# A change to a kernel

A Trainium2 kernel in raw Bass. Each change is traced through the code before it is run; then its result is given, and at the end why.

## The inputs

From the reference program:

~~~python
kernel_name = 'mk_macaron_d1_jaxref_r8_190ac3'
~~~

The reference program's inputs, by name, type and shape:

~~~text
L0_attn_queries: float32 [16, 256, 128]
L0_attn_keys: float32 [1, 512, 128]
L0_attn_values: float32 [1, 512, 128]
L0_attn_Wq_w: float32 [128, 128]
L0_attn_Wq_b: float32 [128]
L0_attn_Wk_w: float32 [128, 128]
L0_attn_Wk_b: float32 [128]
L0_attn_Wv_w: float32 [128, 128]
L0_attn_Wv_b: float32 [128]
L0_ffn_ln_scale: float32 [128]
L0_ffn_ln_bias: float32 [128]
L0_ffn_gate_w: float32 [8, 128]
L0_ffn_Wg: float32 [8, 128, 256]
L0_ffn_Wu: float32 [8, 128, 256]
L0_ffn_Wd: float32 [8, 256, 128]
L0_ffn_sWg: float32 [128, 256]
L0_ffn_sWu: float32 [128, 256]
L0_ffn_sWd: float32 [256, 128]
~~~

## The kernel

This version passes the check below. Parts that the changes do not touch are left out, as marked.

~~~python
from contextlib import ExitStack
import numpy as np
import concourse.bass as bass
from concourse import mybir
F32 = mybir.dt.float32
F32R = mybir.dt.float32r
ALU = mybir.AluOpType
ACT = mybir.ActivationFunctionType
AX = mybir.AxisListType
P = 128
NB, S, H = 16, 256, 128
KEYS, NH, DH = 512, 16, 8
NE, TOPK, INTER = 8, 2, 256
LN_EPS, TOPK_EPS = 1e-5, 1e-5
GT = 4
GTOK = GT * P
NG = NB * S // GTOK
EXP = NE + 1
STEPS = 2 * EXP
KB = KEYS // P
HI, HJ = 4, 4
WCOLS = 2 * INTER + 2 * H
LAG = 3
PRE = 6
RAW = 3
QROWS = 96
LN_VAR = 7
RT, RT_SILU = 27, 7
RING_KINDS = ("S", "PROJ", "YT", "MT")
IN_C, IN_K = 7 * 16, 8 * 16
POOL_SETS = 8
PLACED = 16 * 8
RECIPS = 3
def build(nc, d):
    with ExitStack() as ctx:
        def sb(name, shape, dt=F32):
            return ctx.enter_context(nc.sbuf_tensor(name, shape, dt))
        def sem(name):
            return ctx.enter_context(nc.semaphore(name))
        psum = ctx.enter_context(nc.psum_tensor("psum", [P, 8, 512], F32))
        x = sb("x", [P, NG, GTOK])
        ident = sb("ident", [P, P])
        w_hi = sb("w_hi", [P, EXP, WCOLS], F32R)
        w_lo = sb("w_lo", [P, EXP, WCOLS], F32R)
        k_stack = sb("k_stack", [P, HI, HJ, KEYS], F32R)
        v_pad = sb("v_pad", [P, KB, HI, HJ, 32])
        minus_half = sb("minus_half", [P, GT])
        mean = sb("mean", [P, GT])
# ... lines 49 to 55 left out
        zT = sb("zT", [P, GTOK])
        staging = sb("staging", [P, RAW * WCOLS])
# ... lines 58 to 96 left out
        yT_hi, yT_lo = zT_hi[:, 0, :], zT_lo[:, 0, :]
# ... lines 98 to 104 left out
        acc_a, acc_b, num, den = (staging[:, n * GTOK:(n + 1) * GTOK] for n in range(4))
        rden = out_T[:]
# ... lines 107 to 109 left out
        gates_scaled, ones_set, pool_set, sel_set = sem("gates_scaled"), sem("ones_set"), sem("pool_set"), sem("sel_set")
# ... lines 111 to 127 left out
        y_rounded, y_split, y_added = sem("y_rounded"), sem("y_split"), sem("y_added")
        max_hi, max_lo = sem("max_hi"), sem("max_lo")
        av_done, acc_copied = sem("av_done"), sem("acc_copied")
        num_placed, den_placed = sem("num_placed"), sem("den_placed")
        recip_done, att_done, x_attended = sem("recip_done"), sem("att_done"), sem("x_attended")
        stored = sem("stored")
        G_BANK, U_BANK, BC_BANK, OUT_BANK, Z_BANK, R_BANK = (0, 1), (2, 3), 4, 5, 6, 7
        S_BANK, A_BANK, B_BANK, M_BANK = (0, 2), 4, 5, (6, 7)
        KP_BANK, VP_BANK, GS_BANK = (0, 1, 2, 3), 4, 5
        def bank(b, rows=P):
            return psum[0:rows, b, :]
        def of_group(buf, g):
            return buf[:, bass.ds(g, 1), :].rearrange("p a n -> p (a n)")
        block = ctx.enter_context(nc.Block())
        def ffn_windows(eng, window):
            window(0, 0, PRE, False)
            with eng.Fori(0, NG - 1) as g:
                window(g, PRE, PRE + STEPS, False)
            window(NG - 1, PRE, STEPS, True)
        def group_step(g, k):
            return (g + 1, k - STEPS) if k >= STEPS else (g, k)
        AT_STATS, AT_NORM, AT_STATS2, AT_TURN, AT_COPY, AT_SPLIT, AT_LOGITS = 6, 7, 8, 8, 9, 10, 10
        AT_ROUTE = {11: 0, 12: 1, 14: 2, 15: 3, 16: 4, 17: 5}
        AT_ROUTE_SILU, AT_ROUTE_TURN, AT_ROUTE_COPY = 13, 18, 19
        AT_OUT, AT_OUT_TURN, AT_UPDATE = STEPS + LAG, STEPS + LAG + 1, STEPS + LAG + 2
        def att_events(k, last):
            dg, r = divmod(k, HI * KB)
            i, kb = divmod(r, KB)
            u = HI * dg + i
            ahead = u + (2 if kb == KB - 1 else 1)
            def maxima(j):
                return [] if last and ahead >= HI else [("M", ahead, (kb + 1) % GT, j)]
            out = maxima(0) + [("S", u, kb, 0)] + maxima(1) + [("S", u, kb, 1)] + maxima(2) + [("AV", k - 1)] + maxima(3)
            if kb == (1 if i == HI - 2 else 0) and not (last and u + 2 >= HI):
                out += [("PROJ", u + 2)]
            r = k % (HI * KB)
            if not last:
                out += {6: [("LNS", dg + 1)], 7: [("LNN", dg + 1), ("YT", dg + 1, 0), ("YT", dg + 1, 1)]}.get(r, [])
            if kb == KB - 1 and not (last and u + 1 >= HI):
                out += [("MT", u + 1)]
            if kb == 0 and i in (0, 2):
                out += [("EVAC", 2 * dg + i // 2 - 1)]
            out += [("RECIP", dg - 1, r - 2)] if 2 <= r < 2 + RECIPS else [("POST", dg - 1)] if r == 2 + RECIPS else []
            return out
        def number(events, start):
            out = []
            for ev in events:
                out.append((*ev, start) if ev[0] in RING_KINDS else ev)
                start += ev[0] in RING_KINDS
            return out
        STEP0 = 6
        EARLY_USES = 4
        first_maxima = [("M", 0, qt, j) for qt in range(GT) for j in range(HJ)]
        beside = {6: [("LNS", 0), ("LNN", 0)], 8: [("YT", 0, 0), ("YT", 0, 1)], 10: [("PROJ", 0)], 12: [("PROJ", 1)]}
        beside.update({k: first_maxima[2 * (k - 13):2 * (k - 12)] for k in range(13, STEPS)})
        opening = first_maxima[2 * (STEPS - 13):] + [("MT", 0)] + [("M", 1, 0, j) for j in range(HJ)]
        opening += [e for k in range(STEP0) for e in att_events(k, False)
                    if not (e[0] in ("AV", "EVAC", "RECIP", "POST") and e[1] < 0)]
        RING0 = EARLY_USES + sum(e[0] in RING_KINDS for e in opening)
        opening = number(opening, EARLY_USES - RING0)
        uses = -RING0
        for k, events in beside.items():
            beside[k] = number(events, uses)
            uses += sum(e[0] in RING_KINDS for e in events)
        middle = number([e for k in range(STEP0, STEP0 + HI * KB) for e in att_events(k, False)], 0)
        RING = sum(e[0] in RING_KINDS for e in middle)
        final = [e for k in range(STEP0, HI * KB) for e in att_events(k, True)]
        for k, names in {11: ["stats"], 12: ["norm"], 13: ["stats2", "turn"], 14: ["copy", "split", "logits"], 15: ["route"]}.items():
            at = final.index(("AV", k - 1)) + 1
            final[at:at] = [("NEXT", name) for name in names]
        final = number(final + [("AV", HI * KB - 1), ("EVAC", 1)], 0)
        RING_END = sum(e[0] in RING_KINDS for e in final)
        assert RING % 2 == 0
        def ring_uses(events):
            mt, sc = {}, {}
            for ev in opening + (events if events is not opening else []):
                if ev[0] == "MT":
                    mt[ev[1]] = ev[-1]
                if ev[0] == "S" and ev[3] == 1:
                    sc[ev[1] * KB + ev[2]] = ev[-1]
            return mt, sc
        def ring_bank(use):
            if use < EARLY_USES - RING0:
                return (Z_BANK, R_BANK)[(RING0 + use) % 2]
            return S_BANK[(RING0 + use) % 2]
        def att_windows(eng, window):
            window(0, opening)
            with eng.Fori(0, NG - 1) as g:
                window(g, middle)
            window(NG - 1, final)
        @block.sync
        def _(sp):
            def load_x(g):
                sp.dma_start(x[:, g, :].rearrange("p (b n) -> p b n", b=2),
                             d["x"][2 * g:2 * g + 2].rearrange("b (p t) f -> p b (t f)", t=2)).then_inc(in_x[g], 16)
            def load_expert(e):
                if e >= RAW:
                    sp.wait_ge(w_split, e - RAW + 1)
                wg, wu, wd = (d["sWg"], d["sWu"], d["sWd"]) if e == 0 else (d["Wg"][e - 1], d["Wu"][e - 1], d["Wd"][e - 1])
                r = e % RAW
                sp.dma_start(w_raw[:, r, 0:INTER], wg).then_inc(in_w[r], 16)
                sp.dma_start(w_raw[:, r, INTER:2 * INTER], wu).then_inc(in_w[r], 16)
                sp.dma_start(w_raw[:, r, 2 * INTER:].rearrange("p (i n) -> p i n", i=2),
                             wd.rearrange("(i p) n -> p i n", i=2)).then_inc(in_w[r], 16)
            load_x(0)
            for to, of in ((ident[:], "c_ident"), (expert_ind[:], "c_expert"), (lower[:].rearrange("p e f -> p (e f)"), "c_lower"),
                           (head_ind[:], "c_head"), (gate_t[:], "gate_t"), (ln_scale[:], "ln_scale"), (ln_bias[:], "ln_bias")):
                sp.dma_start(to, d[of]).then_inc(in_c, 16)
            for e in range(EXP):
                load_expert(e)
                if e == RAW - 1:
                    load_x(1)
            for g in range(2, NG):
                load_x(g)
            half = 2 * DH
            def place(g):
                sp.wait_ge(att_done, g)
                for n, of in ((0, acc_a), (1, acc_b)):
                    sp.wait_ge(acc_copied, 2 * g + (n + 1))
                    for to, f0, done in ((den, half, den_placed), (num, 0, num_placed)):
                        for j in range(HJ):
                            sp.dma_start(to[32 * j + n * half:32 * j + (n + 1) * half, :],
                                         of[32 * j + f0:32 * j + f0 + half, :]).then_inc(done, 16)
            with sp.Fori(0, NG) as g:
                place(g)
            with sp.Fori(0, NG) as g:
                sp.wait_ge(x_updated, g + (NG + 1))
                for b in range(2):
                    sp.dma_start(d["out"][bass.ds(2 * g + b, 1)].rearrange("b (p t) f -> (b p) (t f)", t=2),
                                 x[:, bass.ds(g, 1), b * S:(b + 1) * S].rearrange("p a n -> p (a n)")).then_inc(stored, 16)
            sp.wait_ge(stored, 16 * NB)
        @block.tensor
        def _(pe):
            mm = nc.tensor.matmul
            def three(out, w, wl, m, ml, start, stop):
                mm(out, w, m, start=start, stop=False)
                mm(out, w, ml, start=False, stop=False)
                return mm(out, wl, m, start=False, stop=stop)
            def turn(out, in_):
                return nc.tensor.transpose(out, in_, ident[:])
            pe.wait_ge(in_c, IN_C)
            pe.wait_ge(ones_set, 1)
            pe.wait_ge(gates_scaled, 2)
            mm(psum[:, GS_BANK, 0:2 * NE], ones[:], gate_s[:].rearrange("p a e -> p (a e)"),
# ... lines 272 to 274 left out
                def prep_z(g):
                    pe.wait_ge(ln_done, g + 2 * groups + 1)
                    if not (isinstance(g, int) and g == 0):
                        pe.wait_ge(x_updated, g + groups - 1)
                    for t in range(GT):
                        last = turn(psum[:, Z_BANK, t * P:(t + 1) * P], z[:, t, :])
                    last.then_inc(z_turned, 1)
                def prep_logits(g):
                    pe.wait_ge(z_copied, g + groups + 1)
                    pe.wait_ge(route_copied, g + groups)
                    for t in range(GT):
                        last = mm(psum[:, R_BANK, t * NE:(t + 1) * NE], zT[:, t * P:(t + 1) * P], gate_s[:, 0, :],
                                  start=True, stop=True)
                    last.then_inc(logits_ready, 1)
                def turn_route(g):
                    pe.wait_ge(rt_step, g * RT + (groups * RT + RT))
                    for t in range(GT):
                        last = turn(psum[:, R_BANK, t * P:(t + 1) * P], route[:, t, :].bitcast(F32))
                    last.then_inc(route_turned, 1)
# ... lines 294 to 312 left out
                def down(g, s):
                    n = g * STEPS + (s + base)
                    e, i = divmod(s, 2)
                    pe.wait_ge(lo_ready, n + 1)
                    if s == 0:
                        pe.wait_ge(out_copied, g + groups)
                    if ph == 1 and isinstance(g, int) and g == 0 and s == 0:
                        pe.wait_ge(acc_copied, 2 * NG)
                    c = 2 * INTER + i * H
                    three(bank(OUT_BANK), w_hi[:, e, c:c + H], w_lo[:, e, c:c + H], h_hi[:, s % LAG, :],
                          h_lo[:, s % LAG, :], s == 0, s == STEPS - 1).then_inc(down_done, 1)
                def broadcast(g, s):
                    e = s // 2 - 1
                    if ph == 0 and e == 0:
                        pe.wait_ge(sel_set, 1)
                    if e == 0:
                        pe.wait_ge(route_copied, g + groups + 1)
                    pe.wait_ge(h_ready, g * (2 * NE) + (groups * 2 * NE + 2 * e))
                    mm(bank(BC_BANK), expert_sel[:, e, :], of_group(route_T, g % 2),
                       start=True, stop=True).then_inc(bc_ready, 1)
                def finish(g, last_group):
                    pe.wait_ge(out_copied, g + groups + 1)
                    if last_group:
                        pe.wait_ge(h_ready, (groups + NG) * 2 * NE)
                    else:
                        pe.wait_ge(z_copied, g + groups + 2)
                    for t in range(GT):
                        last = turn(psum[:, BC_BANK if last_group else Z_BANK, t * P:(t + 1) * P], out_T[:, t * P:(t + 1) * P])
                    last.then_inc(out_turned, 1)
# ... lines 342 to 368 left out
                def run():
                    if ph == 1:
                        pe.wait_ge(s_freed, RING * (NG - 1) + RING0 + RING_END)
                    ffn_windows(pe, window)
                return {"turn": lambda: prep_z(0), "logits": lambda: prep_logits(0), "run": run}
            first, second = ffn(0), ffn(1)
            def attend(g0, events):
                mt_use, s_use = ring_uses(events)
                def claim(use):
                    if use >= 2 - RING0:
                        pe.wait_ge(s_freed, g0 * RING + (RING0 + use - 1))
                    return ring_bank(use)
                for ev in events:
# ... lines 382 to 386 left out
                    if kind == "S":
# ... lines 388 to 392 left out
                        for j in (2 * jp, 2 * jp + 1):
                            last = mm(bank(b + j % 2), k_stack[:, i, j, kb * P:(kb + 1) * P], q_stack[:, i, :],
                                      start=True, stop=True)
                        last.then_inc(s_filled, 1)
                    elif kind == "M":
                        _, u, qt, j = ev
                        i = u % HI
# ... lines 400 to 402 left out
                        if r == 0:
                            pe.wait_ge(k_stacked, HJ)
                            pe.wait_ge(s_freed, EARLY_USES)
                        if r >= 2:
                            pe.wait_ge(m_freed, g0 * 64 + (r - 1))
                        mm(bank(M_BANK[j % 2]), q_stack[0:QROWS, i, qt * P:(qt + 1) * P], k_stack[0:QROWS, i, j, :],
                           start=True, stop=True).then_inc(m_filled, 1)
                    elif kind == "PROJ":
                        i = ev[1] % HI
                        if i == 0:
                            pe.wait_ge(y_split, g0 + (ev[1] // HI + 1))
                        if use == 2 - RING0:
                            pe.wait_ge(wq_split, 1)
                        three(bank(claim(use), QROWS), wq_hi[:, i, :], wq_lo[:, i, :], yT_hi, yT_lo,
                              True, True).then_inc(s_filled, 1)
                    elif kind == "YT":
                        _, dg, half, _ = ev
                        pe.wait_ge(ln_done, g0 + (dg + NG + 1))
                        b = claim(use)
                        for t in range(2):
                            last = turn(psum[:, b, t * P:(t + 1) * P], z[:, 2 * half + t, :])
                        last.then_inc(s_filled, 1)
                    elif kind == "MT":
                        pe.wait_ge(max_lo, g0 * HI + (ev[1] + 1))
                        if use == EARLY_USES - RING0:
# ... lines 428 to 432 left out
                        last.then_inc(s_filled, 1)
                    elif kind == "AV":
                        k = ev[1]
                        dg, r = divmod(k, HI * KB)
# ... lines 437 to 441 left out
                        if kb == 0 and i % 2 == 0 and 2 * dg + i // 2 - 1 >= 0:
                            pe.wait_ge(acc_copied, g0 * 2 + (2 * dg + i // 2 - 1))
                        for j in range(HJ):
                            last = mm(psum[32 * j:32 * j + 32, A_BANK if i < 2 else B_BANK, :],
# ... lines 446 to 465 left out
        def _(act):
# ... lines 467 to 469 left out
            def round_expert(e):
                act.wait_ge(in_w[e % RAW], 48 * (e // RAW + 1))
                nc.scalar.copy(w_hi[:, e, :], w_raw[:, e % RAW, :]).then_inc(w_rounded, 1)
            def ffn(ph):
                base, groups = ph * NG * STEPS, ph * NG
                def copy_z(g):
                    act.wait_ge(z_turned, g + groups + 1)
                    act.wait_ge(z_split, g + groups)
                    act.wait_ge(logits_ready, g + groups)
                    if ph == 1:
                        act.wait_ge(y_split, NG)
                    nc.scalar.copy(zT[:], bank(Z_BANK)).then_inc(z_copied, 1)
                def route_silu(g):
                    act.wait_ge(rt_step, g * RT + (groups * RT + RT_SILU))
                    nc.scalar.activation(r_silu[:], r_c[:], ACT.Silu).then_inc(rt_silu, 1)
                def copy_route(g):
                    act.wait_ge(route_turned, g + groups + 1)
                    nc.scalar.copy(of_group(route_T, g % 2), bank(R_BANK)).then_inc(route_copied, 1)
                def copy_out(g):
                    act.wait_ge(down_done, g * STEPS + (base + STEPS))
                    act.wait_ge(out_turned, g + groups)
                    nc.scalar.copy(out_T[:], bank(OUT_BANK)).then_inc(out_copied, 1)
                def gates(g, s):
                    n = g * STEPS + (s + base)
                    act.wait_ge(gate_ready, n + 1)
                    if not (ph == 0 and isinstance(g, int) and g == 0 and s < 2):
                        act.wait_ge(up_used, n - 1)
                    nc.scalar.activation(silu[:, s % 2, :], bank(G_BANK[s % 2]), ACT.Silu).then_inc(silu_ready, 1)
                def round_h(g, s):
                    n = g * STEPS + (s + base)
                    if s < 2:
                        act.wait_ge(up_used, n + 1)
                    else:
                        act.wait_ge(h_ready, g * (2 * NE) + (groups * 2 * NE + s - 1))
                    if not (ph == 0 and isinstance(g, int) and g == 0 and s < LAG):
                        act.wait_ge(down_done, n - (LAG - 1))
                    nc.scalar.copy(h_hi[:, s % LAG, :], h[:, s % LAG, :]).then_inc(hi_ready, 1)
# ... lines 507 to 548 left out
            def attend(g0, events):
                for ev in events:
# ... lines 551 to 556 left out
                    if kind == "S":
                        _, u, kb, jp, _ = ev
                        k = u * KB + kb
                        if k >= 2 and jp == 0:
                            act.wait_ge(av_done, g0 * 16 + (k - 1))
                        nc.scalar.activation(probs[:, kb % 2, 2 * jp:2 * jp + 2, :], psum[:, b:b + 2, :], ACT.Exp,
                                             scale=float(DH) ** -0.5).then_inc(s_freed, 1)
                    elif kind == "PROJ":
                        u = ev[1]
                        if u >= 2:
                            act.wait_ge(q_ready, g0 * HI + (u - 1))
                        if use == 2 - RING0:
                            act.wait_ge(k_stacked, HJ)
                        nc.scalar.activation(q_stack[0:QROWS, u % HI, :], bank(b, QROWS), ACT.Relu,
                                             bias=bq[:, u % HI:u % HI + 1]).then_inc(q_rounded, 1)
                        nc.scalar.activation(q_fp[:, u % 2, :], psum[0:32, b, :], ACT.Relu,
                                             bias=bq[0:32, u % HI:u % HI + 1]).then_inc(s_freed, 1)
                    elif kind == "YT":
                        _, dg, half, _ = ev
                        act.wait_ge(y_split, g0 + dg)
                        cols = slice(2 * half * P, 2 * (half + 1) * P)
                        nc.scalar.copy(yT_hi[:, cols], psum[:, b, 0:2 * P]).then_inc(y_rounded, 1)
                        nc.scalar.copy(zT[:, cols], psum[:, b, 0:2 * P]).then_inc(s_freed, 1)
                    elif kind == "MT":
                        nc.scalar.copy(q_stack[QROWS:P, ev[1] % HI, :], psum[QROWS:P, b, :]).then_inc(s_freed, 1)
                    elif kind == "EVAC":
                        n = ev[1]
                        act.wait_ge(av_done, g0 * 16 + 8 * (n + 1))
                        act.wait_ge(num_placed, g0 * PLACED + PLACED * (n // 2))
                        act.wait_ge(den_placed, g0 * PLACED + PLACED * (n // 2))
                        nc.scalar.copy(acc_b if n % 2 else acc_a, bank(B_BANK if n % 2 else A_BANK)).then_inc(acc_copied, 1)
            round_expert(0)
            first["copy"]()
# ... lines 590 to 600 left out
        def _(dve):
            tt, ts = nc.vector.tensor_tensor, nc.vector.tensor_scalar
            stt, cp = nc.vector.scalar_tensor_tensor, nc.vector.tensor_copy
            def spread(v, n):
                return v.unsqueeze(2).broadcast_to([P, GT, n])
            nc.vector.memset(ones[:], 1.0).then_inc(ones_set, 1)
            dve.wait_ge(in_c, IN_C)
            ts(gate_s[:, 0, :], gate_t[:], ln_scale[:], None, ALU.mult).then_inc(gates_scaled, 1)
            ts(gate_s[:, 1, :], gate_t[:], ln_bias[:], None, ALU.mult).then_inc(gates_scaled, 1)
            def moments(n, rows, stat_sem, var_sem, mean_out):
                for t in range(GT):
# ... lines 612 to 614 left out
                total, apart, apart2, m2, var = (ln_tmp[:, c, :] for c in range(5))
                tt(total, mean_e, mean_o, ALU.add).then_inc(var_sem, 1)
                tt(apart, mean_e, mean_o, ALU.subtract).then_inc(var_sem, 1)
                tt(m2, m2_e, m2_o, ALU.add).then_inc(var_sem, 1)
                dve.wait_ge(var_sem, n * LN_VAR + 3)
                ts(mean_out[:], total, 0.5, None, ALU.mult).then_inc(var_sem, 1)
                stt(out=apart2, in0=apart, scalar=0.25, in1=apart, op0=ALU.mult, op1=ALU.mult).then_inc(var_sem, 1)
                ts(var, m2, 1.0 / H, LN_EPS, ALU.mult, ALU.add).then_inc(var_sem, 1)
                dve.wait_ge(var_sem, n * LN_VAR + 6)
                tt(var_eps[:], var, apart2, ALU.add).then_inc(var_sem, 1)
            def norm_stats(n, g):
                moments(n, of_group(x, g), ln_stat, ln_var, mean)
            def norm(n, g):
                dve.wait_ge(ln_rstd, n + 1)
                for t in range(GT):
                    last = ts(z[:, t, :], of_group(x, g)[:, t * H:(t + 1) * H], mean[:, t:t + 1], rstd[:, t:t + 1],
                              ALU.subtract, ALU.mult)
                last.then_inc(ln_done, 1)
            def ffn(ph):
                base, groups = ph * NG * STEPS, ph * NG
                def prep_stats(g):
                    if ph == 0 and isinstance(g, int):
                        dve.wait_ge(in_x[g], 16)
                    if ph == 1:
                        dve.wait_ge(x_attended, 2 * g + 2)
                    norm_stats(g + 2 * groups, g)
                def prep_norm(g):
                    dve.wait_ge(z_turned, g + groups)
                    if ph == 1:
                        dve.wait_ge(y_added, NG)
                    norm(g + 2 * groups, g)
                def prep_stats2(g):
                    dve.wait_ge(ln_done, g + (2 * groups + 1))
                    moments(g + groups, z[:].rearrange("p t f -> p (t f)"), ln_stat2, ln_var2, mean2)
                def prep_round(g):
                    dve.wait_ge(z_copied, g + groups + 1)
                    cp(of_group(zT_hi, g % 2), zT[:]).then_inc(z_rounded, 1)
                def prep_route(g, part):
                    n = g + groups
                    def done(ins):
                        ins.then_inc(rt_step, 1)
                    def after(step):
                        dve.wait_ge(rt_step, n * RT + step)
# ... lines 658 to 722 left out
                def product(g, s):
# ... lines 724 to 728 left out
                    if s < 2:
                        tt(h[:, s % LAG, :], silu[:, s % 2, :], bank(U_BANK[s % 2]), ALU.mult).then_inc(up_used, 1)
                    else:
                        dve.wait_ge(h_ready, g * (2 * NE) + (groups * 2 * NE + s - 2))
                        tt(act_up[:], silu[:, s % 2, :], bank(U_BANK[s % 2]), ALU.mult).then_inc(up_used, 1)
                        dve.wait_ge(bc_ready, g * NE + (groups * NE + s // 2))
                        dve.wait_ge(up_used, n + 1)
                        tt(h[:, s % LAG, :], act_up[:], bank(BC_BANK), ALU.mult).then_inc(h_ready, 1)
                def update(g, last_group):
                    dve.wait_ge(out_turned, g + groups + 1)
                    stt(out=of_group(x, g), in0=bank(BC_BANK if last_group else Z_BANK), scalar=0.5, in1=of_group(x, g),
                        op0=ALU.mult, op1=ALU.add).then_inc(x_updated, 1)
                def window(g, k0, k1, last):
                    for k in range(k0, k1):
                        if last and ph == 0:
                            attend(0, beside.get(k - 1, []))
                        product(*group_step(g, k))
                        if k < 2:
                            prep_route(g, 2 * k + 2)
                            prep_route(g, 2 * k + 3)
                        if ph == 0 and k < PRE:
                            split_expert(RAW + k)
                        if ph == 0 and k == PRE - 1:
                            for x_g in range(1, NG):
                                dve.wait_ge(in_x[x_g], 16)
                            keys_values()
                        if ph == 1 and PRE - 1 - RECIPS <= k < PRE - 1:
                            reciprocals(NG - 1, k - (PRE - 1 - RECIPS))
                        if ph == 1 and k == PRE - 1:
                            post(NG - 1)
                        if not last:
                            if k == AT_STATS:
                                prep_stats(g + 1)
                            if k == AT_NORM:
                                prep_norm(g + 1)
                            if k == AT_STATS2:
                                prep_stats2(g + 1)
                            if k == AT_SPLIT:
                                prep_round(g + 1)
# ... lines 768 to 771 left out
                    if last:
                        update(g, True)
                        if ph == 0:
                            attend(0, beside.get(STEPS - 1, []))
                def open_route():
                    prep_route(0, 0)
                    prep_route(0, 1)
                return {"stats": lambda: prep_stats(0), "norm": lambda: prep_norm(0), "stats2": lambda: prep_stats2(0),
                        "split": lambda: prep_round(0), "route": open_route, "run": lambda: ffn_windows(dve, window)}
            first, second = ffn(0), ffn(1)
            def split_expert(e):
                dve.wait_ge(w_rounded, e + 1)
                tt(w_lo[:, e, :], w_raw[:, e % RAW, :], w_hi[:, e, :].bitcast(F32), ALU.subtract).then_inc(w_split, 1)
            def keys_values():
                nc.vector.memset(k_parts[QROWS:P, :, :].bitcast(F32), 1.0).then_inc(k_split, 1)
                for i in range(HI):
                    dve.wait_ge(k_ready, 2 * i + 2)
                    tt(k_parts[32:64, i, :], k_fp[32:64, i, :], k_parts[32:64, i, :].bitcast(F32), ALU.subtract).then_inc(k_split, 1)
            def reciprocals(g, part):
                at = [GTOK * n // RECIPS // DH * DH for n in range(RECIPS + 1)]
                a, b = at[part], at[part + 1]
                dve.wait_ge(den_placed, g * PLACED + PLACED)
                nc.vector.reciprocal(rden[:, a:b], den[:, a:b]).then_inc(recip_done, 1)
            def post(g):
                dve.wait_ge(recip_done, g * RECIPS + RECIPS)
                dve.wait_ge(num_placed, g * PLACED + PLACED)
                tt(num, num, rden, ALU.mult).then_inc(att_done, 1)
                dve.wait_ge(att_done, g + 1)
                dve.wait_ge(y_added, g + 1)
                for t in range(2):
                    xs = of_group(x, g).rearrange("p (b k t) -> p b k t", b=2, t=2)[:, :, :, t]
                    tt(xs, xs, num.rearrange("p (b t k) -> p b t k", b=2, t=2)[:, :, t, :], ALU.add).then_inc(x_attended, 1)
            first["stats"]()
            first["norm"]()
            for e in range(NE):
                last = ts(expert_sel[:, e, :], ones[:], expert_ind[:, e:e + 1], None, ALU.mult)
            last.then_inc(sel_set, 1)
            dve.wait_ge(gates_summed, 1)
            cp(gate_sum[:].rearrange("p a e -> p (a e)"), psum[:, GS_BANK, 0:2 * NE]).then_inc(sums_read, 1)
            first["stats2"]()
            split_expert(0)
# ... lines 813 to 818 left out
            dve.wait_ge(v_projected, 1)
            tt(v_fp, bank(VP_BANK).rearrange("p (k c) -> p k c", k=KB), bv[:].unsqueeze(1).broadcast_to([P, KB, H]),
               ALU.add).then_inc(v_ready, 1)
            cp(wq_hi[:], wq_raw).then_inc(wq_rounded, 1)
            dve.wait_ge(wq_rounded, 1)
            tt(wq_lo[:], wq_raw, wq_hi[:].bitcast(F32), ALU.subtract).then_inc(wq_split, 1)
            def attend(g0, events):
                mt_use, _ = ring_uses(events)
                for ev in events:
# ... lines 828 to 830 left out
                    if kind == "M":
                        _, u, qt, j = ev
                        dve.wait_ge(m_filled, g0 * 64 + (16 * u + 4 * qt + j + 1))
                        nc.vector.tensor_reduce(neg_max[:, u % 2, qt, j:j + 1], bank(M_BANK[j % 2]), AX.X, ALU.max,
                                                negate=True).then_inc(m_freed, 1)
                        if qt == GT - 1 and j == HJ - 1:
                            dve.wait_ge(m_freed, g0 * 64 + 16 * (u + 1))
                            if u >= 1:
                                dve.wait_ge(s_filled, g0 * RING + (RING0 + mt_use[u - 1] + 1))
                            cp(max_stage[:, :, QROWS:QROWS + HJ], neg_max[:, u % 2]).then_inc(max_hi, 1)
                            dve.wait_ge(max_hi, g0 * HI + (u + 1))
                            tt(max_stage[:, :, QROWS + HJ:QROWS + 2 * HJ], neg_max[:, u % 2],
                               max_stage[:, :, QROWS:QROWS + HJ].bitcast(F32), ALU.subtract).then_inc(max_lo, 1)
                    elif kind == "LNS":
                        norm_stats(g0 + (ev[1] + NG), g0 + ev[1])
                    elif kind == "LNN":
                        g = g0 + ev[1]
                        dve.wait_ge(y_added, g)
                        norm(g + NG, g)
                    elif kind == "RECIP":
                        reciprocals(g0 + ev[1], ev[2])
                    elif kind == "POST":
                        post(g0 + ev[1])
            first["run"]()
            att_windows(dve, attend)
            second["run"]()
        @block.gpsimd
        def _(pool):
            nc.gpsimd.memset(minus_half[:], -0.5).then_inc(pool_set, 1)
            nc.gpsimd.memset(route[:].bitcast(F32), 0.0).then_inc(pool_set, 1)
            nc.gpsimd.memset(max_stage[:].bitcast(F32), 0.0).then_inc(pool_set, 1)
            nc.gpsimd.memset(v_pad[:], 0.0).then_inc(pool_set, 1)
            pool.wait_ge(pool_set, 4)
            for i in range(HI):
                c = 2 * DH + DH * (i % 2)
                nc.gpsimd.memset(v_pad[:, :, i, :, c:c + DH], 1.0).then_inc(pool_set, 1)
            pool.wait_ge(pool_set, POOL_SETS)
            def inverse_root(n, var_sem, out, out_sem):
                pool.wait_ge(var_sem, n * LN_VAR + LN_VAR)
                nc.gpsimd.tensor_tensor(out[:], var_eps[:], minus_half[:], ALU.pow).then_inc(out_sem, 1)
            def ffn(ph):
                base, groups = ph * NG * STEPS, ph * NG
                def prep_stats(g):
                    inverse_root(g + 2 * groups, ln_var, rstd, ln_rstd)
                def prep_norm(g):
                    inverse_root(g + groups, ln_var2, rstd2, ln_rstd2)
                def prep_split(g):
                    pool.wait_ge(z_rounded, g + groups + 1)
                    nc.gpsimd.tensor_tensor(of_group(zT_lo, g % 2), zT[:], of_group(zT_hi, g % 2).bitcast(F32),
                                            ALU.subtract).then_inc(z_split, 1)
                def split_h(g, s):
                    n = g * STEPS + (s + base)
                    pool.wait_ge(hi_ready, n + 1)
                    nc.gpsimd.tensor_tensor(h_lo[:, s % LAG, :], h[:, s % LAG, :], h_hi[:, s % LAG, :].bitcast(F32),
                                            ALU.subtract).then_inc(lo_ready, 1)
                def window(g, k0, k1, last):
                    for k in range(k0, k1):
                        if last and ph == 0:
                            attend(0, beside.get(k - 1, []))
                        if k >= 1:
                            split_h(*group_step(g, k - 1))
                        if not last:
                            if k == AT_STATS:
                                prep_stats(g + 1)
                            if k == AT_STATS2:
                                prep_norm(g + 1)
                            if k == AT_SPLIT:
                                prep_split(g + 1)
                    if last:
                        split_h(g, STEPS - 1)
                        if ph == 0:
                            attend(0, beside.get(STEPS - 1, []))
                return {"stats": lambda: prep_stats(0), "stats2": lambda: prep_norm(0), "split": lambda: prep_split(0),
                        "run": lambda: ffn_windows(pool, window)}
            first, second = ffn(0), ffn(1)
            def attend(g0, events):
                for ev in events:
                    kind, use = ev[0], ev[-1]
                    if kind == "NEXT" and ev[1] in second:
                        second[ev[1]]()
                    if kind == "LNS":
                        inverse_root(g0 + (ev[1] + NG), ln_var, rstd, ln_rstd)
                    elif kind == "PROJ":
                        u = ev[1]
                        i = u % HI
                        pool.wait_ge(s_freed, g0 * RING + (RING0 + use + 1))
                        pool.wait_ge(q_rounded, g0 * HI + (u + 1))
                        nc.gpsimd.tensor_tensor(q_stack[0:32, i, :], q_fp[:, u % 2, :],
                                                q_stack[0:32, i, :].bitcast(F32), ALU.subtract).then_inc(q_ready, 1)
                    elif kind == "YT" and ev[2] == 1:
                        g = g0 + ev[1]
                        pool.wait_ge(s_freed, g0 * RING + (RING0 + use + 1))
                        pool.wait_ge(y_rounded, 2 * g + 2)
                        nc.gpsimd.tensor_tensor(yT_lo, zT[:], yT_hi.bitcast(F32), ALU.subtract).then_inc(y_split, 1)
                        nc.gpsimd.tensor_tensor(of_group(x, g), of_group(x, g), z[:].rearrange("p t f -> p (t f)"),
                                                ALU.add).then_inc(y_added, 1)
            pool.wait_ge(ones_set, 1)
            first["stats"]()
            first["stats2"]()
            first["split"]()
            first["run"]()
            att_windows(pool, attend)
            second["run"]()
def kernel(L0_attn_queries, L0_attn_keys, L0_attn_values, L0_attn_Wq_w, L0_attn_Wq_b, L0_attn_Wk_w, L0_attn_Wk_b,
           L0_attn_Wv_w, L0_attn_Wv_b, L0_ffn_ln_scale, L0_ffn_ln_bias, L0_ffn_gate_w, L0_ffn_Wg, L0_ffn_Wu, L0_ffn_Wd,
           L0_ffn_sWg, L0_ffn_sWu, L0_ffn_sWd):
# ... lines 937 to 939 left out
    def arr(a):
        return np.ascontiguousarray(np.asarray(a))
    def stack_weights(w):
        w = arr(w).T.reshape(H, HJ, HI, DH).transpose(0, 2, 1, 3).reshape(H, HI, 1, HJ * DH)
        return np.ascontiguousarray(np.repeat(w, 3, axis=2).reshape(H, HI * QROWS))
    def stack_bias(b):
        b = arr(b).reshape(HJ, HI, DH).transpose(0, 2, 1).reshape(HJ * DH, HI)
        return np.ascontiguousarray(np.tile(b, (3, 1)))
    p = np.arange(P)
# ... lines 949 to 953 left out
    arrays = {
# ... lines 955 to 957 left out
        "bv": np.ascontiguousarray(np.tile(arr(L0_attn_Wv_b)[None, :], (P, 1))),
# ... lines 959 to 965 left out
    d = {n: nc.dram_tensor(f"in_{n}", a.shape, mybir.dt.from_np(a.dtype), kind="ExternalInput").ap() for n, a in arrays.items()}
    d["out"] = nc.dram_tensor("out_x", (NB, S, H), F32, kind="ExternalOutput").ap()
# ... lines 968 to 971 left out
~~~

## The check

Each version is built for the chip and then run in the instruction-level simulator with its race detector on. The run must end, and the outputs must be finite and agree with the reference within bounds. A version can fail by a data race, a semaphore race, a deadlock, NaN or inf, wrong values, a read of memory that it has not written, or a refusal by the build. The simulator fills memory that was never written with NaN and refuses most reads of bytes that still belong to an earlier tile.

## Change 1, to the kernel above

~~~diff
--- before.py
+++ after.py
@@ -30,7 +30,7 @@
 IN_C, IN_K = 7 * 16, 8 * 16
 POOL_SETS = 8
 PLACED = 16 * 8
-RECIPS = 3
+RECIPS = 6
 def build(nc, d):
     with ExitStack() as ctx:
         def sb(name, shape, dt=F32):
@@ -150,24 +150,28 @@
         AT_ROUTE = {11: 0, 12: 1, 14: 2, 15: 3, 16: 4, 17: 5}
         AT_ROUTE_SILU, AT_ROUTE_TURN, AT_ROUTE_COPY = 13, 18, 19
         AT_OUT, AT_OUT_TURN, AT_UPDATE = STEPS + LAG, STEPS + LAG + 1, STEPS + LAG + 2
+        AV_LAG = 2
+        AT_RECIP, STEP0 = 3, 6
         def att_events(k, last):
             dg, r = divmod(k, HI * KB)
             i, kb = divmod(r, KB)
             u = HI * dg + i
             ahead = u + (2 if kb == KB - 1 else 1)
-            def maxima(j):
-                return [] if last and ahead >= HI else [("M", ahead, (kb + 1) % GT, j)]
-            out = maxima(0) + [("S", u, kb, 0)] + maxima(1) + [("S", u, kb, 1)] + maxima(2) + [("AV", k - 1)] + maxima(3)
-            if kb == (1 if i == HI - 2 else 0) and not (last and u + 2 >= HI):
+            m = [] if last and ahead >= HI else [("M", ahead, (kb + 1) % GT, j) for j in range(HJ)]
+            recip = [("RECIP", dg - 1, 2 * (r - AT_RECIP) + n) for n in range(2) if 0 <= 2 * (r - AT_RECIP) < RECIPS]
+            out = m[:2] + recip[:1]
+            if not last:
+                out += {6: [("LNS", dg + 1)], 7: [("LNN", dg + 1)], 8: [("YT", dg + 1, 0)], 9: [("YT", dg + 1, 1)]}.get(r, [])
+            if kb == (2 if i == HI - 2 else 0) and not (last and u + 2 >= HI):
                 out += [("PROJ", u + 2)]
-            r = k % (HI * KB)
-            if not last:
-                out += {6: [("LNS", dg + 1)], 7: [("LNN", dg + 1), ("YT", dg + 1, 0), ("YT", dg + 1, 1)]}.get(r, [])
             if kb == KB - 1 and not (last and u + 1 >= HI):
                 out += [("MT", u + 1)]
-            if kb == 0 and i in (0, 2):
+            out += [("AV", k - AV_LAG)]
+            if r % (2 * KB) == AV_LAG - 1:
                 out += [("EVAC", 2 * dg + i // 2 - 1)]
-            out += [("RECIP", dg - 1, r - 2)] if 2 <= r < 2 + RECIPS else [("POST", dg - 1)] if r == 2 + RECIPS else []
+            out += m[2:] + recip[1:] + [("S", u, kb, 0), ("S", u, kb, 1)]
+            if r == STEP0 - 1:
+                out += [("POST", dg - 1)]
             return out
         def number(events, start):
             out = []
@@ -175,7 +179,6 @@
                 out.append((*ev, start) if ev[0] in RING_KINDS else ev)
                 start += ev[0] in RING_KINDS
             return out
-        STEP0 = 6
         EARLY_USES = 4
         first_maxima = [("M", 0, qt, j) for qt in range(GT) for j in range(HJ)]
         beside = {6: [("LNS", 0), ("LNN", 0)], 8: [("YT", 0, 0), ("YT", 0, 1)], 10: [("PROJ", 0)], 12: [("PROJ", 1)]}
@@ -193,9 +196,9 @@
         RING = sum(e[0] in RING_KINDS for e in middle)
         final = [e for k in range(STEP0, HI * KB) for e in att_events(k, True)]
         for k, names in {11: ["stats"], 12: ["norm"], 13: ["stats2", "turn"], 14: ["copy", "split", "logits"], 15: ["route"]}.items():
-            at = final.index(("AV", k - 1)) + 1
+            at = final.index(("AV", k - AV_LAG)) + 1
             final[at:at] = [("NEXT", name) for name in names]
-        final = number(final + [("AV", HI * KB - 1), ("EVAC", 1)], 0)
+        final = number(final + [("AV", HI * KB - n) for n in range(AV_LAG, 0, -1)] + [("EVAC", 1)], 0)
         RING_END = sum(e[0] in RING_KINDS for e in final)
         assert RING % 2 == 0
         def ring_uses(events):
@@ -410,7 +413,7 @@
                     elif kind == "PROJ":
                         i = ev[1] % HI
                         if i == 0:
-                            pe.wait_ge(y_split, g0 + (ev[1] // HI + 1))
+                            pe.wait_ge(y_split, g0 * 2 + 2 * (ev[1] // HI + 1))
                         if use == 2 - RING0:
                             pe.wait_ge(wq_split, 1)
                         three(bank(claim(use), QROWS), wq_hi[:, i, :], wq_lo[:, i, :], yT_hi, yT_lo,
@@ -477,7 +480,7 @@
                     act.wait_ge(z_split, g + groups)
                     act.wait_ge(logits_ready, g + groups)
                     if ph == 1:
-                        act.wait_ge(y_split, NG)
+                        act.wait_ge(y_split, 2 * NG)
                     nc.scalar.copy(zT[:], bank(Z_BANK)).then_inc(z_copied, 1)
                 def route_silu(g):
                     act.wait_ge(rt_step, g * RT + (groups * RT + RT_SILU))
@@ -573,7 +576,7 @@
                                              bias=bq[0:32, u % HI:u % HI + 1]).then_inc(s_freed, 1)
                     elif kind == "YT":
                         _, dg, half, _ = ev
-                        act.wait_ge(y_split, g0 + dg)
+                        act.wait_ge(y_split, g0 * 2 + 2 * dg)
                         cols = slice(2 * half * P, 2 * (half + 1) * P)
                         nc.scalar.copy(yT_hi[:, cols], psum[:, b, 0:2 * P]).then_inc(y_rounded, 1)
                         nc.scalar.copy(zT[:, cols], psum[:, b, 0:2 * P]).then_inc(s_freed, 1)
@@ -752,10 +755,8 @@
                             for x_g in range(1, NG):
                                 dve.wait_ge(in_x[x_g], 16)
                             keys_values()
-                        if ph == 1 and PRE - 1 - RECIPS <= k < PRE - 1:
-                            reciprocals(NG - 1, k - (PRE - 1 - RECIPS))
-                        if ph == 1 and k == PRE - 1:
-                            post(NG - 1)
+                        if ph == 1 and k < RECIPS:
+                            reciprocals(NG - 1, k)
                         if not last:
                             if k == AT_STATS:
                                 prep_stats(g + 1)
@@ -792,15 +793,6 @@
                 a, b = at[part], at[part + 1]
                 dve.wait_ge(den_placed, g * PLACED + PLACED)
                 nc.vector.reciprocal(rden[:, a:b], den[:, a:b]).then_inc(recip_done, 1)
-            def post(g):
-                dve.wait_ge(recip_done, g * RECIPS + RECIPS)
-                dve.wait_ge(num_placed, g * PLACED + PLACED)
-                tt(num, num, rden, ALU.mult).then_inc(att_done, 1)
-                dve.wait_ge(att_done, g + 1)
-                dve.wait_ge(y_added, g + 1)
-                for t in range(2):
-                    xs = of_group(x, g).rearrange("p (b k t) -> p b k t", b=2, t=2)[:, :, :, t]
-                    tt(xs, xs, num.rearrange("p (b t k) -> p b t k", b=2, t=2)[:, :, t, :], ALU.add).then_inc(x_attended, 1)
             first["stats"]()
             first["norm"]()
             for e in range(NE):
@@ -849,8 +841,6 @@
                         norm(g + NG, g)
                     elif kind == "RECIP":
                         reciprocals(g0 + ev[1], ev[2])
-                    elif kind == "POST":
-                        post(g0 + ev[1])
             first["run"]()
             att_windows(dve, attend)
             second["run"]()
@@ -896,6 +886,8 @@
                                 prep_norm(g + 1)
                             if k == AT_SPLIT:
                                 prep_split(g + 1)
+                        if ph == 1 and k == PRE - 1:
+                            post(NG - 1)
                     if last:
                         split_h(g, STEPS - 1)
                         if ph == 0:
@@ -908,7 +900,9 @@
                     kind, use = ev[0], ev[-1]
                     if kind == "NEXT" and ev[1] in second:
                         second[ev[1]]()
-                    if kind == "LNS":
+                    if kind == "POST":
+                        post(g0 + ev[1])
+                    elif kind == "LNS":
                         inverse_root(g0 + (ev[1] + NG), ln_var, rstd, ln_rstd)
                     elif kind == "PROJ":
                         u = ev[1]
@@ -917,14 +911,25 @@
                         pool.wait_ge(q_rounded, g0 * HI + (u + 1))
                         nc.gpsimd.tensor_tensor(q_stack[0:32, i, :], q_fp[:, u % 2, :],
                                                 q_stack[0:32, i, :].bitcast(F32), ALU.subtract).then_inc(q_ready, 1)
-                    elif kind == "YT" and ev[2] == 1:
-                        g = g0 + ev[1]
+                    elif kind == "YT":
+                        g, half = g0 + ev[1], ev[2]
+                        cols = slice(2 * half * P, 2 * (half + 1) * P)
                         pool.wait_ge(s_freed, g0 * RING + (RING0 + use + 1))
-                        pool.wait_ge(y_rounded, 2 * g + 2)
-                        nc.gpsimd.tensor_tensor(yT_lo, zT[:], yT_hi.bitcast(F32), ALU.subtract).then_inc(y_split, 1)
-                        nc.gpsimd.tensor_tensor(of_group(x, g), of_group(x, g), z[:].rearrange("p t f -> p (t f)"),
-                                                ALU.add).then_inc(y_added, 1)
-            pool.wait_ge(ones_set, 1)
+                        pool.wait_ge(y_rounded, 2 * g + (half + 1))
+                        nc.gpsimd.tensor_tensor(yT_lo[:, cols], zT[:, cols], yT_hi[:, cols].bitcast(F32),
+                                                ALU.subtract).then_inc(y_split, 1)
+                        if half == 1:
+                            nc.gpsimd.tensor_tensor(of_group(x, g), of_group(x, g), z[:].rearrange("p t f -> p (t f)"),
+                                                    ALU.add).then_inc(y_added, 1)
+            def post(g):
+                pool.wait_ge(recip_done, g * RECIPS + RECIPS)
+                pool.wait_ge(num_placed, g * PLACED + PLACED)
+                nc.gpsimd.tensor_tensor(num, num, rden, ALU.mult).then_inc(att_done, 1)
+                pool.wait_ge(att_done, g + 1)
+                pool.wait_ge(y_added, g + 1)
+                for t in range(2):
+                    xs = of_group(x, g).rearrange("p (b k t) -> p b k t", b=2, t=2)[:, :, :, t]
+                    nc.gpsimd.tensor_tensor(xs, xs, num.rearrange("p (b t k) -> p b t k", b=2, t=2)[:, :, t, :], ALU.add).then_inc(x_attended, 1)
             first["stats"]()
             first["stats2"]()
             first["split"]()
~~~

### Trace

1. The diff, in order.
 - `RECIPS` goes 3 to 6: column cuts in `reciprocals`, counts on `recip_done`.
 - `att_events` is reordered. AV lags by two k, S comes last, YT halves move to r=8 and 9, PROJ moves to kb 2 for i=2, EVAC moves to r%8==1, RECIP is at r=3..5 in pairs, POST at r=5. `STEP0` stays 6.
 - `final` splices NEXT after `("AV", k-2)` and ends with AV 14, AV 15, EVAC 1.
 - `y_split` counts two per group: waits on PE PROJ, ACT `copy_z`, ACT YT.
 - In phase 1 DVE runs `reciprocals(NG-1, k)` for k<6. `post` moves from DVE to Pool, at k==PRE-1 and at POST events.
 - Pool YT works by halves of `yT_lo`, with `y_added` after half 1. `pool.wait_ge(ones_set, 1)` goes away.

2. Ring counts. Middle covers k=6..21: S gives 32, PROJ 4, YT 2, MT 4, so RING=42, even. Opening k=0..5 has MT(0), then S 12, PROJ(2) at k=0, MT(1) at k=3, and PROJ(3) where i=1, kb=0, k=4. That adds 1+12+1+1+1=16, so RING0=20.

3. PROJ placement. For i=2, kb==2 (k=10) gives PROJ(4); i=3, kb 0 (k=12) gives PROJ(5). YT halves are at r=8 and r=9, before PROJ at r=10. PE waits `y_split >= g0*2 + 2*(u//4+1)`: for u=4 that is 4, met by dg=1 half 1. `beside` PROJ(0) needs 2, from the YT(0) halves at key 8. ACT YT dg=1 waits `y_split>=2`. `copy_z` needs 2*NG=16; each of 8 groups gives two. These counts close.

4. yT overwrite: can YT(dg+1) overwrite `yT_hi` while PROJ(3) still reads it? PROJ(3) is at k=4, use in the ring before; YT at r=8 claims a bank through `s_freed`, and ACT handles YT after ACT has consumed PROJ(3) (filled). Pool writes `yT_lo` half 0 after `s_freed` for YT. That closes. ACT's second YT half writes `zT` columns 256..511 while Pool works on columns 0..255: disjoint. `yT_hi` half 1 likewise. ACT's second half needs only `y_split >= 2*dg`, the previous group. Closed.

5. `z` life. LNN(dg+1) at r=7 writes `z` after `dve.wait_ge(y_added, g)`. The PE YT reads of `z` for g-1 precede `s_freed` and the Pool add. Pool's `z` read comes in half 1 with `y_added`. `mean` and `rstd` are ordered as before.

6. AV and probs. PE AV(k-2) in the event for k comes before S(k). ACT S(k) with jp==0 waits `av_done >= k-1`, so AV(k-2) is complete. PE issues AV(k-2) before S(k), so there is no cycle. PE AV(k-2) needs S(k-2) exps; the ring use looked up by `ring_uses` keys on `ev[1]*KB+ev[2]`. In the middle window, AV(4) and AV(5) come from k=6 and 7; their S are in the opening, held in `sc` by `opening`, with negative uses. For later g, k=4 of the relative numbering lies in opening with use relative to RING0; does the same offset hold for iteration g? At iteration g the previous middle ran k=20,21, relative 4,5. Their uses sit in middle's tail. Relative to the next base they are use-42. Opening's tail: k=4 events are PROJ(3), S, S; k=5 S, S. Middle's tail k=20 has PROJ(u=5+2=7), S, S; k=21 S, S. The same tail, so the offsets agree. MT(1) at k=3 against MT(5) at k=19 agree too.

7. EVAC. r%8==1: at k=1 EVAC(2dg-1), after AV(k-2)=AV(15 of the previous group); `av_done >= 8*(n+1)`, with n=2dg-1 giving 16dg. At k=9, n=2dg, AV(7) done: 8(2dg+1). On ACT, EVAC comes before S(k) of the same event; PE issues that AV before S(k). PE AV needs only S(k-2). No cycle. The guard on PE: `if kb == 0 and i % 2 == 0` for AV's own k waits `acc_copied >= 2dg+i//2-1`. AV(16), with dg=1, i=0, kb=0, is issued in event k=18, and waits `acc_copied>=1`. AV with i=0 writes A_BANK, last evacuated by n=2dg-2, count 2dg-1. Count 1 for dg=1 is right. AV(8) needs B's previous evacuation n=2dg-1, count 2dg; the wait is 2dg+1-1=2dg. Good. PE's AV(8) in event k=10 follows EVAC at k=9.

8. EVAC of n=1 at k=17 (r=1) waits `num_placed >= PLACED*(n//2)`, and that is 0; n=2 at k=25 waits 128. Placement by SP needs, for group g, `att_done >= g`, then `acc_copied`. Are `acc_a` and `den` staging slots safe? EVAC 2dg (r=9) overwrites `acc_a` after placement of group dg-1. `place(g)` waits `att_done >= g`. With post of group dg-1 at r=5 of group dg, `num`/`den` free before `place(dg)`. `den` is read by reciprocals, all before `recip_done` reaches 6g+6, then the mult gives `att_done`. Closed.

9. RECIP pairs at r=3,4,5: parts 2*(r-3)+n = 0..5, condition `0 <= 2*(r-3) < 6`. POST at r=5 comes on Pool; DVE emits parts 4 and 5 at r=5, one before and one after AV. For dg=0 in opening those with dg-1=-1 are filtered. In middle k=6..21, r=3..5 occurs at k=19..21 with dg=1, so `("RECIP", 0, part)`, g0+0. Good. In `final`, k=6..15 has no RECIP, so group 7 is left to phase 1. Cuts: `512*n//6//8*8` = 0, 80, 168, 256, 336, 424, 512. They cover all columns.

10. `rden = out_T[:]`. Phase 1 `copy_out` overwrites `out_T`. DVE reciprocals at k=0..5, post on Pool at k=5, while `copy_out` waits `down_done` for the step-17 down, far after k=5. Is the Pool read of `rden` ordered before it? Pool's queue: post precedes `split_h` for later steps, and those give `lo_ready` that down needs. Issue order on Pool alone is not completion across cores, but post waits `att_done >= g+1` after the multiply, so the multiply is complete. Closed. In the other direction, group 0's rden writes come after phase 0's last `turn`, since `update` waited `out_turned`.

11. Does the next DVE reciprocal, group g+1, overwrite `rden` before Pool multiplies group g? It waits `den_placed >= (g+1)*128+128`, whose DMAs wait `att_done >= g+1`. SP thus gates it. Closed.

12. `x_attended` and `x`. post adds to `x[g]` on Pool, after `y_added >= g+1` and `att_done`. Phase 1 `prep_stats(g)` waits `x_attended >= 2g+2`. Both increments are on Pool; with two adds per group, count 2g+2 is exact. The two adds touch disjoint strides. At phase 1, NG-1=7's `prep_stats` is at k=6 of g=6; post ran at k=5 of the first window. `y_added`'s add of x is in place per partition.

13. Deadlock in phase 1: does Pool's post at k=5 stop `split_h`, or hang? It needs `num_placed` 1024, from SP, from `acc_copied` 16 by EVAC(1) in `final`, and group 7's `place` waits `att_done >= 7`. att_done 7 comes from POST(dg 0 of g0=6) at middle's end. Reached. DVE's reciprocals at k=0 wait for `den_placed` of that group; place needs no phase 1 work. PE down(0,0) waits `acc_copied`. No cycle.

14. `num` and `den` occupy `staging`, along with weights' raw and others; `place(0)` waits only on `acc_copied`, as before. Does phase 1 `h`-like storage alias them? `post` ends at k=5 as before; the aliases in lines 58 to 104 are left out.

15. Pool's `post` is defined after `attend` in the Pool block, and `window` uses it as a closure. Calls happen in `first["run"]()`, after the `def post`. In the phase 0 tail, `attend(0, beside…)` has no POST. Name resolution closes. Pool operands: `num`, `rden` and `x` are SBUF float32, `mult` and `add`; legal. The AP `xs` has dims p, b, k, 4-byte. `num` rearranged is b, k, matching. PSUM is untouched.

16. `ones_set` wait removed on Pool. `nc.gpsimd` memsets write no `ones`; `minus_half` and the rest wait `pool_set`. What used the wait? Pool reads `var_eps`, `zT`, `h`, not `ones`; the visible Pool code has no such read. Is `minus_half` ready? `pool_set` 8 covers it.

17. NEXT splice in `final`: keys 11..15 look for `("AV", 9..13)`; those exist in k=11..15. Splices are inserted before numbering, so tuples match. In the PE queue, "turn" at k=13 writes Z_BANK=6 (`M_BANK` includes 6 and 7). In `final`, maxima end when ahead>=4: u=3 starts at k=12, and k=11 with kb=3 has ahead 4, so the last M is at k=10, but MT(3) is at k=11. "turn" at 13 follows `ln_done`, by DVE after all reduces. Closed. "copy" waits `y_split` 16: final YTs do not exist, since group 7's YT ran in middle. `z` overwritten by "norm" at k=12 waits `y_added` NG. Fine.

18. MT timing. MT(u+1) at kb=3 needs `max_lo` u+2, whose M events for u+1 must precede it. Maxima for ahead: kb=0..2 give qt 1..3 of u+1; kb=3 gives qt 0 of u+2. So all of u+1's maxima end at kb=2. MT at kb=3 follows. M for u+1 reads `q_stack[0:96]`, needing PROJ(u+1) and Pool's `q_ready`. M(u+2, qt 0) sits first at kb=3 of u; PROJ(u+2) is at kb 0 of u, or kb 2 for i=2. In order: PROJ(4) at k=10 kb=2, M(4,0,·) first at k=11. PROJ needs ACT and Pool; from r=6 to r=9 Pool's queue holds only YT, LNS. ACT PROJ(4) precedes S(10). No cycle. ACT's PROJ(u) overwrites `q_stack` slot u%4 and `q_fp[u%2]`: PROJ(4) at k=10 overwrites slot 0, last read by S(3) at k=3. PROJ(7) at k=20 overwrites slot 3, last read by S(15), whose `s_freed` the ACT itself issued. `q_fp` waits `q_ready >= u-1`. Closed.

19. Pool stall: POST at r=5 comes after PROJ at r=4 in Pool's order, and post waits `num_placed` for group dg-1, from EVAC at r=1. ACT's EVAC(2dg-1) waits no Pool work behind this POST. DVE's RECIP at r=3 waits `den_placed`, which follows from the same. DVE M events before it feed PE, while PE's AV and S go on. DVE waiting for `den_placed` cannot stop ACT from reaching EVAC at r=1: its inputs, S to k=16 and AV to 15, need MT and M events issued earlier. Closed.

20. MT's write by DVE to `max_stage` waits `s_filled` of `mt_use[u-1]`. For middle's first relative u=2 (M at qt 3, k=6), u-1=1, MT(1) from opening at k=3. For relative u=5 MT(4) is in the middle at k=15. Fine.

21. Forecast. No fault found. The riskiest new access is Pool's `tensor_tensor(num, num, rden)`, closed by the `recip_done` and `num_placed` waits before it and by SP's `att_done` wait after it. The left-out alias lines and the AV wait remain unseen. A pass is the likelier outcome.

Verdict before the run: it passes the check (chance of passing: 77 in 100).

### Result

The version failed with a data race.

~~~text
RaceCondition: Single-core race (core 0)
WRITE(staging) without proper synchronization with prior op READ(staging) which is Pool instruction #265, but this WRITE is only synchronized with Pool instructions through #264. The current op is SDMA packets on HWDGE queue of SP (qSPDynamicHW) engines 0,1,2,3,4,5,6,7,8,9,10,11,12,13,14,15 (#158 on engine 0).
Prior Instruction I-5809 :  PL TensorTensor out=[dt.float32@x_set:R[Pool_tmp_5814][[4096, 128], [2, 256]]] in=[dt.float32@x_set:R[Pool_tmp_5814][[4096, 128], [2, 256]], dt.float32@staging_set+1024:[[2304, 128], [256, 2], [1, 128]]] op=AluOpType.add  update:S[x_attended]++1
Current Instruction I-115 :  SP DMACopy out=[dt.float32@staging_set+1024:[[2304, 16], [1, 512]]] in=[dt.float32@staging_set:[[2304, 16], [1, 512]]] queue=qSPDynamicHW mode=Copy oob_is_err=True cce_op=AluOpType.bypass single_packet=False ant_dge_precooked=False  update:S[num_placed]+=16
~~~

## Trying a fix

The WRITE is SP's I-115, a DMA of `place` from `acc_a` into `num` (`staging_set+1024`), incrementing `num_placed`. The READ is Pool #265, I-5809. Its `num` operand also starts at +1024, so it is the t=0 residual add. SP is covered only through #264, the multiply that increments `att_done`, because `place(g)` waits `att_done >= g` and both adds still read `num` afterwards. On DVE, later DVE work feeding the next EVAC could order those reads. Change 1 moved `post` to Pool, where the next `y_split` serves PROJ(4) at k=10, too late for EVAC at k=9. SP must wait for both adds: `x_attended >= 2 * g`. Moving the `att_done` increment would break `post`'s own wait after the multiply. The other printed reader of these slots, `reciprocals`, is closed by `recip_done`.

~~~diff
--- before.py
+++ after.py
@@ -245,5 +245,5 @@
             half = 2 * DH
             def place(g):
-                sp.wait_ge(att_done, g)
+                sp.wait_ge(x_attended, 2 * g)
                 for n, of in ((0, acc_a), (1, acc_b)):
                     sp.wait_ge(acc_copied, 2 * g + (n + 1))
~~~

Each post adds two to `x_attended`, so `2 * g` covers both adds of every group before g, and with them the multiply and the reciprocals. Group g's own increments follow its `num_placed` wait, so they come after SP's wait. The adds need only `y_added` beyond the multiply, and that comes earlier in Pool's queue, so no cycle is visible. The remaining risk is a second race hidden by this one, perhaps over a left-out alias or the removed `ones_set` wait. Chance of passing: 84 in 100.

The patched version passed the check.

The run confirms that waiting for both adds closes the reported race, and the check found no second fault behind it; the patched version was not run on a chip. It cures the fault. The `den` copies now wait for the adds too, although the adds do not read `den`. "too late for EVAC at k=9" misses `LNS` at r=6, which already orders `middle`; `final` has neither `LNS` nor PROJ(4).

## Why change 1 failed

A buffer's next writer on another engine must be ordered after its last reader, by its own wait or by a chain of waits. The `att_done` increment marks the end of the multiply, not of `post`.

In the passing kernel `post` ran on DVE. Later `M` reductions on that queue raised `m_freed`. PE needed those counts before the AVs behind EVAC, so `acc_copied` came after the adds. Moving `post` to Pool cut that chain. In `middle`, Pool's `LNS` behind POST still ties Pool to DVE and PE through `ln_rstd` and `ln_done`. `final` has no `LNS` before its first EVAC. The colliding pair is therefore likely group 6's add against `place(7)`, though the message names no group.

By the Trainium skill's page "Trainium Architecture — The Big Picture", unsynchronised access to shared memory is a real hazard, so the failing version's output on a chip could be wrong (not run).

The trace in hindsight. Step 8 failed. It called `num`/`den` "free before `place(dg)`" because `place(g)` waits `att_done >= g`, and its closing argument followed only `den`.

Step 21 named the multiply as the riskiest access and closed it with "SP's `att_done` wait after it". That wait covers the multiply but not the adds. Step 12 followed the adds only for `x`. Step 11's argument is sound for `rden`, whose last read is the multiply, but it does not extend to `num`. Step 15 has a slip without effect: `post` is first called in `att_windows(pool, attend)`, not in `first["run"]()`, and both come after `def post`.

Asking which wait puts SP behind the adds would have led to `acc_copied`. In `final` the first count that group 7's placement needs rests on ACT, PE and DVE work, with no Pool operation issued after POST. The patched version puts the adds into SP's own wait instead.

To carry over. When a block moves to another engine, list every read that follows its semaphore increment. Check that the buffer's next writer is ordered after all of those reads, directly or through a chain of waits, including in the final window, where linking events drop out.
